# Layer-0 final layer norm of the GNN kernel: per-group scales on VectorE, row normalisation moved mostly to ScalarE, and x1 stores overlapped with the block loop

A Trainium2 kernel in raw Bass, reviewed for correctness before it was run.

## The reference

~~~python
import numpy as np
import jax
import jax.numpy as jnp
def _softmax(x, axis=-1):
    return jax.nn.softmax(x, axis=axis)
def _gelu(x):
    return jax.nn.gelu(x, approximate=True)
def _silu(x):
    return jax.nn.silu(x)
def _sigmoid(x):
    return jax.nn.sigmoid(x)
def _layernorm(x, axis=-1, eps=1e-05):
    m = jnp.mean(x, axis=axis, keepdims=True)
    v = jnp.var(x, axis=axis, keepdims=True)
    return (x - m) / jnp.sqrt(v + eps)
def _scatter_add(tgt, idx, src, axis=0):
    return tgt.at[idx].add(src)
def _segment_sum(src, seg, n):
    return jax.ops.segment_sum(src, seg, n)
kernel_name = 'mk_gnn_resnorm_d2_gnn_r8_f32ec6'
def setup_inputs(seed: int=0):
    np.random.seed(seed)
    _w = jnp.asarray
    def _rec_inputs():
        import jax
        import jax.numpy as jnp
        _gk = jax.random.key(seed)
        x = -0.0003713 + 1 * jax.random.normal(jax.random.fold_in(_gk, 1), (6250, 256), jnp.float32)
        _s = jax.random.randint(jax.random.fold_in(_gk, 2), (50000,), 0, 6250, jnp.int32)
        _d = jax.random.randint(jax.random.fold_in(_gk, 3), (50000,), 0, 6250, jnp.int32)
        _loop = jnp.arange(6250, dtype=jnp.int32)
        src = jnp.concatenate([_s, _d, _loop])
        dst = jnp.concatenate([_d, _s, _loop])
        _o = jnp.argsort(dst, stable=True)
        src = src[_o]
        dst = dst[_o]
        edge_weight1 = jax.random.uniform(jax.random.fold_in(_gk, 12), (106250, 1), jnp.float32, 0.0, 0.999998)
        return (x, src, dst, edge_weight1)
    x, src, dst, edge_weight1 = _rec_inputs()
    def _L0_gnn_setup():
        import jax, jax.numpy as jnp
        import numpy as np
        N_NODES = 6250
        DIM_H = 256
        N_EDGES = 100000
        LN_EPS = 1e-05
        def _layer_norm(x, g, b):
            mu = jnp.mean(x, axis=-1, keepdims=True)
            var = jnp.mean(jnp.square(x - mu), axis=-1, keepdims=True)
            return (x - mu) * jax.lax.rsqrt(var + LN_EPS) * g + b
        key = jax.random.key(seed)
        ks = jax.random.split(key, 12)
        d = DIM_H
        def lin(k, fan_in, fan_out):
            lim = 1.0 / np.sqrt(fan_in)
            kw, kb = jax.random.split(k)
            W = jax.random.uniform(kw, (fan_in, fan_out), jnp.float32, -lim, lim)
            b = jax.random.uniform(kb, (fan_out,), jnp.float32, -lim, lim)
            return (W, b)
        h = jax.random.normal(ks[0], (N_NODES, d), jnp.float32)
        e = jax.random.randint(ks[1], (2, N_EDGES), 0, N_NODES, jnp.int64)
        d2 = jax.random.uniform(ks[2], (N_EDGES, 1), jnp.float32)
        mW1, mb1 = lin(ks[3], 2 * d + 1, d)
        mW2, mb2 = lin(ks[4], d, d)
        ln_g = jnp.ones((d,), jnp.float32)
        ln_b = jnp.zeros((d,), jnp.float32)
        uW1, ub1 = lin(ks[5], 2 * d, d)
        uW2, ub2 = lin(ks[6], d, d)
        return {'h': h, 'e': e, 'd2': d2, 'mW1': mW1, 'mb1': mb1, 'ln_g': ln_g, 'ln_b': ln_b, 'mW2': mW2, 'mb2': mb2, 'uW1': uW1, 'ub1': ub1, 'uW2': uW2, 'ub2': ub2}
    _L0_gnn_all = _L0_gnn_setup()
    _L0_gnn_in = {k: v for k, v in _L0_gnn_all.items() if k in ('mW1', 'mb1', 'ln_g', 'ln_b', 'mW2', 'mb2', 'uW1', 'ub1', 'uW2', 'ub2')}
    del _L0_gnn_all
    def _L1_gnn_setup():
        import jax, jax.numpy as jnp
        import numpy as np
        DIM = 256
        HIDDEN = 256
        NUM_ENT = 25000
        NUM_TRI = 25000
        NUM_EDGES = 75000
        key = jax.random.key(seed)
        k1, k2, k3, k4, k5 = jax.random.split(key, 5)
        entity_emb = jax.random.normal(k1, (NUM_ENT, DIM), dtype=jnp.float32)
        src_idx = jax.random.randint(k2, (NUM_EDGES,), 0, NUM_ENT, dtype=jnp.int64)
        dst_idx = jax.random.randint(k3, (NUM_EDGES,), 0, NUM_TRI, dtype=jnp.int64)
        entity_triangle_index = jnp.stack([src_idx, dst_idx], axis=0)
        bound = 1.0 / np.sqrt(DIM)
        W = jax.random.uniform(k4, (HIDDEN, DIM), minval=-bound, maxval=bound, dtype=jnp.float32)
        b = jax.random.uniform(k5, (HIDDEN,), minval=-bound, maxval=bound, dtype=jnp.float32)
        return {'entity_emb': entity_emb, 'entity_triangle_index': entity_triangle_index, 'num_triangles': NUM_TRI, 'W': W, 'b': b}
    _L1_gnn_all = _L1_gnn_setup()
    _L1_gnn_in = {k: v for k, v in _L1_gnn_all.items() if k in ('W', 'b')}
    del _L1_gnn_all
    return {'x': x, 'src': src, 'dst': dst, 'edge_weight1': edge_weight1, 'L0_gnn_mW1': _L0_gnn_in['mW1'], 'L0_gnn_mb1': _L0_gnn_in['mb1'], 'L0_gnn_ln_g': _L0_gnn_in['ln_g'], 'L0_gnn_ln_b': _L0_gnn_in['ln_b'], 'L0_gnn_mW2': _L0_gnn_in['mW2'], 'L0_gnn_mb2': _L0_gnn_in['mb2'], 'L0_gnn_uW1': _L0_gnn_in['uW1'], 'L0_gnn_ub1': _L0_gnn_in['ub1'], 'L0_gnn_uW2': _L0_gnn_in['uW2'], 'L0_gnn_ub2': _L0_gnn_in['ub2'], 'L1_gnn_W': _L1_gnn_in['W'], 'L1_gnn_b': _L1_gnn_in['b']}
def reference(x, src, dst, edge_weight1, L0_gnn_mW1, L0_gnn_mb1, L0_gnn_ln_g, L0_gnn_ln_b, L0_gnn_mW2, L0_gnn_mb2, L0_gnn_uW1, L0_gnn_ub1, L0_gnn_uW2, L0_gnn_ub2, L1_gnn_W, L1_gnn_b):
    import jax
    import jax.numpy as jnp
    def _L0_gnn_ref(h, e, d2, mW1, mb1, ln_g, ln_b, mW2, mb2, uW1, ub1, uW2, ub2):
        import jax, jax.numpy as jnp
        import numpy as np
        N_NODES = 6250
        DIM_H = 256
        N_EDGES = 100000
        LN_EPS = 1e-05
        def _layer_norm(x, g, b):
            mu = jnp.mean(x, axis=-1, keepdims=True)
            var = jnp.mean(jnp.square(x - mu), axis=-1, keepdims=True)
            return (x - mu) * jax.lax.rsqrt(var + LN_EPS) * g + b
        ei, ej = (e[0], e[1])
        hi = h[ei]
        hj = h[ej]
        x = jnp.concatenate((hi, hj, d2), axis=-1)
        msg = jax.nn.silu(x @ mW1 + mb1)
        msg = _layer_norm(msg, ln_g, ln_b)
        msg = jax.nn.silu(msg @ mW2 + mb2)
        agg = jax.ops.segment_sum(msg, ei, num_segments=h.shape[0])
        y = jnp.concatenate((h, agg), axis=-1)
        y = jax.nn.silu(y @ uW1 + ub1) @ uW2 + ub2
        return h + y
    def _L1_gnn_ref(entity_emb, entity_triangle_index, num_triangles, W, b):
        import jax, jax.numpy as jnp
        import numpy as np
        DIM = 256
        HIDDEN = 256
        NUM_ENT = 25000
        NUM_TRI = 25000
        NUM_EDGES = 75000
        src_idx = entity_triangle_index[0]
        dst_idx = entity_triangle_index[1]
        msgs = entity_emb[src_idx]
        agg = jax.ops.segment_sum(msgs, dst_idx, num_segments=num_triangles)
        counts = jax.ops.segment_sum(jnp.ones((src_idx.shape[0],), dtype=entity_emb.dtype), dst_idx, num_segments=num_triangles)
        agg = jnp.where(counts[:, None] > 0, agg / jnp.maximum(counts, 1.0)[:, None], agg)
        tri_out = jax.nn.relu(agg @ W.T + b)
        return tri_out
    edge_index = jnp.stack([src, dst])
    x = _layernorm(x + _L0_gnn_ref(x, edge_index, edge_weight1, L0_gnn_mW1, L0_gnn_mb1, L0_gnn_ln_g, L0_gnn_ln_b, L0_gnn_mW2, L0_gnn_mb2, L0_gnn_uW1, L0_gnn_ub1, L0_gnn_uW2, L0_gnn_ub2), axis=-1)
    x = _layernorm(x + _L1_gnn_ref(x, edge_index, 6250, L1_gnn_W, L1_gnn_b), axis=-1)
    return x
_drawn_inputs = setup_inputs
def setup_inputs(seed=0):
    import zlib
    import numpy as np
    out = dict(_drawn_inputs(seed))
    spreads = {'L0_gnn_ln_g': (1.0, 0.2), 'L0_gnn_ln_b': (0.0, 0.1)}
    factors = {'edge_weight1': 43.935, 'L0_gnn_mb1': 3.034, 'L0_gnn_ub1': 8.0, 'L0_gnn_ub2': 3.058}
    for name, (base, spread) in spreads.items():
        noise = np.random.default_rng([zlib.crc32(name.encode()), seed]).standard_normal(out[name].shape)
        drawn = base * np.exp(spread * noise) if base else spread * noise
        out[name] = jnp.asarray(drawn.astype(out[name].dtype))
    for name, factor in factors.items():
        out[name] = (out[name] * factor).astype(out[name].dtype)
    return out
~~~

## The kernel before

This version passed the check below.

Parts that the change does not touch are left out, as marked.

~~~python
import concourse.bass as bass
from concourse import mybir
from contextlib import ExitStack
N = 6250
D = 256
E = 106250
P = 128
H = D // P
LN_EPS = 1e-5
QT = 4
TILES = -(-E // P)
CHUNKS = -(-TILES // P)
FULL = E // P
REST = E - FULL * P
NB = 125
BLOCKS = N // NB
QUADS = -(-(TILES + BLOCKS - 1) // QT)
VISITS = QUADS * QT
ROWS = N + NB
PAD = N
SUMROWS = 50 * P
TABLES = QT
PARTS = 3
CW = D + 1
ROUND = 1.5 * 2.0 ** 23
MAGIC = 0x5F3759DF
XSLOTS = 4
NEWTON = 3
NEWTON_OPS = 3 + 3 * NEWTON
TILE_QUADS = -(-TILES // QT)
RING = 64
RING_QUADS = RING // QT
WIDE = 8
BEHIND = BLOCKS - 1
LAG = -(-BEHIND // QT) + 1
LATER_RING = BEHIND + WIDE * QT
assert RING - BEHIND < 4 * QT and RING_QUADS == LAG + 2 and TILE_QUADS % WIDE == 0
assert BLOCKS * NB == N and SUMROWS >= N + P and REST > 0 and NB + PARTS == P and D == 256
def gnn(nc, x, src, dst, edge_w, mW1, mb1, ln_g, ln_b, mW2, mb2, uW1, ub1, uW2, ub2, W, b, out):
    f32, i32, bf16 = mybir.dt.float32, mybir.dt.int32, mybir.dt.bfloat16
    ALU = mybir.AluOpType
    ACT = mybir.ActivationFunctionType
    AX = mybir.AxisListType
    p_tab = nc.dram_tensor("p_tab", (ROWS, D), f32, kind="Internal").ap()
    rec_tab = nc.dram_tensor("rec_tab", (CHUNKS * P * P, 3), f32, kind="Internal").ap()
    x1_tab = nc.dram_tensor("x1_tab", (ROWS, D), f32, kind="Internal").ap()
    loc_tab = nc.dram_tensor("loc_tab", (1, VISITS * P), bf16, kind="Internal").ap()
    wgt_tab = nc.dram_tensor("wgt_tab", (PARTS, VISITS * P), bf16, kind="Internal").ap()
    sums = [nc.dram_tensor(f"sum_{r}", (SUMROWS, D), f32, kind="Internal").ap() for r in range(TABLES)]
    with ExitStack() as ctx:
        def sb(name, shape, dt=f32):
            return ctx.enter_context(nc.sbuf_tensor(name, shape, dt))
        def sem(name):
            return ctx.enter_context(nc.semaphore(name))
# ... lines 55 to 63 left out
        BIG_W = BLOCKS * PARTS * D // 2
        RING0_W = RING * D
        WORK_W = 10240
# ... lines 67 to 69 left out
        ROWS_W = BLOCKS * CW
        rows = arena[:, 0:ROWS_W].rearrange("p (j c) -> p j c", j=BLOCKS)
        ring = arena[:, ROWS_W:ROWS_W + LATER_RING * CW].rearrange("p (s c) -> p s c", s=LATER_RING)
        LATE = 31000
# ... lines 74 to 121 left out
        VCH = -(-VISITS // P)
# ... lines 123 to 178 left out
        W_ALL = CHUNKS * P
# ... lines 180 to 187 left out
        ps = ctx.enter_context(nc.psum_tensor("ps", [P, 8, 512], f32))
        PM, PZ, PP, PK = 0, 2, 4, 6
        def flat(ap):
            return ap.rearrange("p a b -> p (a b)")
        SPLIT = ((0, 112), (112, NB))
        GROUP = 10
        STORES = 32 * (BLOCKS // GROUP)
# ... lines 195 to 212 left out
        s_xrows, s_x1st, s_out, s_ones, s_padrows = (sem("s_xrows"), sem("s_x1st"), sem("s_out"), sem("s_ones"),
                                                     sem("s_padrows"))
        s_slots, s_esrct, s_esrc = sem("s_slots"), sem("s_esrct"), sem("s_esrc")
        s_vtr, s_wvis, s_vtab, s_late = sem("s_vtr"), sem("s_wvis"), sem("s_vtab"), sem("s_late")
        s_ring = [sem(f"s_ring{i}") for i in range(WIDE)]
        EDGE = [["gat0", "gat1", "gat2", "gat3", "loc0", "loc1", "wgt0", "wgt1", "hott", "keyt", "apart", "same", "dup", "dif", "sidx", "qexp", "pre",
                 "keys", "silu", "bst", "mom", "newt", "norm", "ztr", "zev", "mm", "msg", "ded", "tot", "added0", "added1", "added2", "added3"],
                ["hot", "agg", "acc"]]
        e = [{n: sem(f"e{l}_{n}") for n in EDGE[l]} for l in range(2)]
        BLOCK = ["load0", "load1", "xcopy", "half", "agg", "cnt", "cols", "colev", "hmm", "hpre", "hid", "hcols", "hcolev",
                 "omm", "oadd", "res", "stat", "mom", "newt", "norm"]
        k = [{n: sem(f"b{l}_{n}") for n in BLOCK} for l in range(2)]
        s_mean, s_biased, s_shift = sem("s_mean"), sem("s_biased"), sem("s_shift")
        s_norm1 = {n: sem(f"s_norm1_{n}") for n in ("dve", "act")}
        block = ctx.enter_context(nc.Block())
        def steps(eng, n, lag, step, ahead=0, by=2, slots=2, first=4):
            lo = max(first, (lag + 3) // by * by)
            hi = (n - ahead) // by * by
            for q in range(-ahead, lo):
                step(q, q % slots)
            with eng.Fori(lo // by, hi // by) as it:
                for k_ in range(by):
                    step(it * by + k_, k_ % slots)
            for q in range(hi, n + lag):
                step(q, q % slots)
        TAIL_QUADS = QUADS - TILE_QUADS
        TAIL = TAIL_QUADS + 1
        SHARE = BLOCKS - GROUP // 2
        def whole_blocks(j):
            return range(max(0, QT * j - 2), min(BLOCKS, QT * j + 2))
        assert QT * TILE_QUADS >= TILES + 1 and QT * TAIL_QUADS + 2 >= BLOCKS
        AHEAD = LAG + 2
        PLACES_AT, WTR_AT = 28, 8
        def message_loop(eng, step):
            hi = (TILE_QUADS - LAG) // 4 * 4
            for q in range(-AHEAD, 4):
                step(q, q % 4)
            with eng.Fori(1, hi // 4) as it:
                for k_ in range(4):
                    step(it * 4 + k_, k_)
            for q in range(hi, TILE_QUADS + 2):
                step(q, q % 4)
        def live(q, n):
            return not isinstance(q, int) or 0 <= q < n
        def half_count(q):
            return q // 2 + 1
        def later(q, n):
            return not isinstance(q, int) or q >= n
        def inverse_root(dve, v, w, sem_, at, beside=lambda i: None):
            nc.vector.tensor_scalar(w[2].bitcast(i32), v.bitcast(i32), 1, None, ALU.logical_shift_right)\
                .then_inc(sem_, 1)
            nc.vector.tensor_scalar(w[1], v, -0.5, None, ALU.mult).then_inc(sem_, 1)
            beside(0)
            dve.wait_ge(sem_, at + 1)
            nc.vector.tensor_scalar(w[3].bitcast(i32), w[2].bitcast(i32), -1.0, float(MAGIC), ALU.mult, ALU.add)\
                .then_inc(sem_, 1)
            beside(1)
            for i in range(NEWTON):
                dve.wait_ge(sem_, at + 3 + 3 * i)
                nc.vector.tensor_tensor(w[2], w[3], w[3], ALU.mult).then_inc(sem_, 1)
                beside(2 + 3 * i)
                dve.wait_ge(sem_, at + 4 + 3 * i)
                nc.vector.tensor_tensor(w[0], w[2], w[1], ALU.mult).then_inc(sem_, 1)
                beside(3 + 3 * i)
                dve.wait_ge(sem_, at + 5 + 3 * i)
                nc.vector.scalar_tensor_tensor(out=w[3], in0=w[0], scalar=1.5, in1=w[3], op0=ALU.add, op1=ALU.mult)\
                    .then_inc(sem_, 1)
                beside(4 + 3 * i)
        def zero_sums(eng, table):
            eng.dma_start(table.rearrange("(p a) d -> p a d", p=P),
                          zeros[:, :].unsqueeze(1).to_broadcast([P, SUMROWS // P, D])).then_inc(s_tables, 16)
        def visit_blocks(eng, q, regs):
            eng.load(regs, vblk[:, bass.ds(q * QT, QT)])
            return [eng.snap(reg, min_val=0, max_val=BLOCKS - 1) for reg in regs]
        def tiles_down(eng):
            eng.wait_ge(s_flag, 1)
            return eng.value_load(down_i[0:1, 0:1], min_val=0, max_val=TILES)
        @block.sync
        def _(sp):
# ... lines 292 to 303 left out
            for dest, row in ((w1cf[:, 0, :], mW1[2 * D:2 * D + 1, :]), (b1b[:, :], mb1), (b2f[:, 0, :], mb2)):
                row = row if len(row.shape) == 2 else row.rearrange("(a n) -> a n", a=1)
                sp.dma_start(dest, row.to_broadcast([P, D])).then_inc(s_weights, 16)
            for a, row in enumerate((ln_g, ln_b)):
                for h in range(H):
# ... lines 309 to 349 left out
            def store_places():
                sp.wait_ge(s_wvis, 5)
                whole = VISITS // P
                for held, row in ((locv, loc_tab[0, :]), *((wvis[:, i], wgt_tab[i, :]) for i in range(PARTS))):
                    row = row.rearrange("(v n) -> v n", n=P)
                    sp.dma_start(row[0:whole * P, :].rearrange("(c v) n -> v c n", v=P), held[:, 0:whole, :])\
                        .then_inc(s_vtab, 16)
                    sp.dma_start(row[whole * P:VISITS, :], held[0:VISITS - whole * P, whole, :]).then_inc(s_vtab, 16)
                sp.wait_ge(s_wpart, 5)
                sp.dma_start(big[NB:P, :, :, :].rearrange("p j k d -> p j (k d)"),
# ... lines 360 to 367 left out
            for g in range(BLOCKS // GROUP):
                for a, z in SPLIT:
                    sp.dma_start(rows[a:z, g * GROUP:(g + 1) * GROUP, 0:D], by_place(x, g)[a:z]).then_inc(s_xrows, 16)
            sp.wait_ge(e[0]["silu"], 2 * TILE_QUADS)
            for dest, arr in ((u1, uW1), (u2, uW2), (wl, W)):
                sp.dma_start(dest[:, :, :], arr.rearrange("(k p) d -> p k d", p=P)).then_inc(s_late, 16)
            for dest, row in ((ub1b, ub1), (ub2b, ub2), (blb, b)):
                sp.dma_start(dest[:, :], row.rearrange("(a n) -> a n", a=1).to_broadcast([P, D])).then_inc(s_late, 16)
            for u in range(QT):
                sp.wait_ge(e[0][f"added{u}"], 16 * TILE_QUADS)
            def load_0(q, par):
                if later(q, 2):
                    sp.wait_ge(k[0]["half"], q - 1)
                for r in range(TABLES):
                    sp.dma_start(blk[:, par, r, :], sums[r][bass.ds(q * NB, P), :]).then_inc(k[0][f"load{par}"], 16)
            steps(sp, BLOCKS, 0, load_0)
            def store(g, to, stored):
                for a, z in SPLIT:
                    sp.dma_start(by_place(to, g)[a:z], rows[a:z, g * GROUP:(g + 1) * GROUP, 0:D]).then_inc(stored, 16)
            for g in range(BLOCKS // GROUP):
                sp.wait_ge(k[0]["norm"], GROUP * (g + 1))
                store(g, x1_tab[0:N, :], s_x1st)
            sp.wait_ge(s_x1st, STORES)
            def load_1(q, par):
                if later(q, 2):
                    sp.wait_ge(k[1]["res"], q - 1)
                sp.dma_start(xin[:, par, :], x1_tab[bass.ds(q * NB, P), :]).then_inc(k[1][f"load{par}"], 16)
            for q in range(BLOCKS):
                load_1(q, q % 2)
                if q % GROUP == GROUP - 1 and q >= 3 * GROUP - 1:
                    g = q // GROUP - 2
                    sp.wait_ge(s_norm1["act"], GROUP * (g + 1))
                    store(g, out, s_out)
            sp.wait_ge(s_norm1["act"], BLOCKS - GROUP)
            store(BLOCKS // GROUP - 2, out, s_out)
            sp.wait_ge(s_norm1["act"], SHARE)
# ... lines 404 to 407 left out
        def _(pool):
            nc.gpsimd.memset(loaded[:, 0:2, CHUNKS - 1, :].bitcast(i32), PAD).then_inc(s_pad, 2)
            nc.gpsimd.memset(loaded[:, 2, CHUNKS - 1, :], 0.0).then_inc(s_pad, 1)
            nc.gpsimd.memset(zeros[:, :], 0.0).then_inc(s_zeroed, 1)
# ... lines 412 to 416 left out
            nc.gpsimd.memset(onesf[:, :], 1.0).then_inc(s_const, 1)
            nc.gpsimd.iota(trash_i[:, :], pattern=[[0, QT]], base=N, channel_multiplier=1).then_inc(s_constc, 1)
            nc.gpsimd.iota(tnum_i[:, :], pattern=[[P, CHUNKS]], base=0, channel_multiplier=1).then_inc(s_constc, 1)
            nc.gpsimd.iota(viota_i[:, :], pattern=[[1, VISITS]], base=0, channel_multiplier=0).then_inc(s_constc, 1)
            pool.wait_ge(s_constc, 7)
            for mat, op, fill, base in ((ident, ALU.not_equal, 1.0, 0), (lower, ALU.is_gt, 0.0, 0),
# ... lines 423 to 495 left out
            steps(pool, BLOCKS, 0, copy_x)
            pool.wait_ge(s_x1st, STORES)
            pool.wait_ge(s_tables, 16 * TABLES)
            pool.wait_ge(s_esrc, 1)
# ... lines 500 to 515 left out
        def _(pe):
# ... lines 517 to 536 left out
            HV = VISITS // 2
# ... lines 538 to 712 left out
            slot_regs = [pe.alloc_register(f"pe_slot{u}") for u in range(QT)]
            def aggregate(q, k_, beside=lambda u: None):
                par = k_ % 2
                pe.load(slot_regs, wslot[:, bass.ds(q * QT, QT)])
# ... lines 717 to 758 left out
            for j in range(TAIL):
                pe.wait_ge(e[1]["acc"], QT * (TILE_QUADS + j))
                own = list(whole_blocks(j))
                def beside(u):
                    if u < len(own):
                        block_1(own[u], own[u] % 2)
# ... lines 765 to 771 left out
        def _(ac):
# ... lines 773 to 798 left out
            def silu(q, par, v, rows_):
                if v == 0:
                    ac.wait_ge(s["pre"], QT * (q + LAG) if not isinstance(q, int) else QT * min(q + LAG, QUADS))
                    if later(q, 2):
                        ac.wait_ge(s["ztr"], 2 * (q - 1))
# ... lines 804 to 806 left out
            def compare(q, par):
# ... lines 808 to 811 left out
                for u in range(QT):
                    nc.scalar.activation(same[:, par, u, :], ps[:, PK, u * P:(u + 1) * P], ACT.Square,
                                         bias=key[:, par, u:u + 1], scale=-1.0).then_inc(s["apart"], 1)
                ac.wait_ge(s["apart"], QT * (q + 1))
                nc.scalar.activation(same[:, par, :, :], same[:, par, :, :], ACT.Relu, bias=onesf[:, 0:1], scale=-1.0)\
                    .then_inc(s["same"], 1)
            def norm_columns(q, par, h):
# ... lines 819 to 821 left out
                nc.scalar.activation(zt[:, par, h, :], ps[:, PZ + h, :], ACT.Identity,
                                     bias=gb[:, h, 1:2], scale=gb[:, h, 0:1]).then_inc(s["zev"], 1)
            def message(q, par):
                ac.wait_ge(s["mm"], q + 1)
# ... lines 826 to 859 left out
            t = k[0]
            def block_0(q, par):
                if live(q, BLOCKS):
                    ac.wait_ge(t["cols"], q + 1)
# ... lines 864 to 869 left out
                    ac.wait_ge(t["hpre"], q - 1)
                    if later(q - 2, 2):
                        ac.wait_ge(t["hcols"], q - 3)
                    nc.scalar.activation(hid[0:NB, par, :], hpre[0:NB, par, :], ACT.Silu).then_inc(t["hid"], 1)
                if live(q - 3, BLOCKS):
                    o = 1 - par
                    ac.wait_ge(t["hcols"], q - 2)
                    if later(q - 3, 2):
                        ac.wait_ge(t["omm"], q - 4)
                    nc.scalar.activation(hcol[:, o, :, 0:NB],
                                         ps[:, PP + o, 0:H * P].rearrange("p (h n) -> p h n", n=P)[:, :, 0:NB],
                                         ACT.Copy).then_inc(t["hcolev"], 1)
            steps(ac, BLOCKS, 3, block_0, by=4)
            t = k[1]
            def columns_1(q, par):
                ac.wait_ge(t["cols"], q + 1)
                if later(q, 2):
                    ac.wait_ge(t["omm"], q - 1)
                nc.scalar.activation(col[:, par, 0:H, 0:NB],
                                     ps[:, PP + par, 0:H * P].rearrange("p (h n) -> p h n", h=H)[:, :, 0:NB],
                                     ACT.Copy).then_inc(t["colev"], 1)
            def mean(q, par):
                ac.wait_ge(t["cnt"], 2 * ((q + 2) // QT + 1))
                ac.wait_ge(t["omm"], q + 1)
                if later(q, 2):
                    ac.wait_ge(s_biased, q - 1)
                nc.scalar.activation(hpre[0:NB, par, :], ps[0:NB, PK + par, 0:D], ACT.Identity,
                                     scale=cnt[:, 1, q:q + 1]).then_inc(s_mean, 1)
            def normalise_rows(q):
                if q % GROUP == 0:
                    ac.wait_ge(s_shift, q // GROUP + 1)
                nc.scalar.activation(rows[0:NB, q, 0:D], rows[0:NB, q, 0:D], ACT.Identity,
                                     bias=shiftb[:, q:q + 1], scale=nwb[:, 3, q:q + 1]).then_inc(s_norm1["act"], 1)
            BEHIND_ROWS = GROUP + 8
            for q in range(BLOCKS + BEHIND_ROWS):
# ... lines 905 to 911 left out
        def _(dve):
            dve.wait_ge(s_edges, 16 * 9)
            nc.vector.tensor_copy(ends[:, :, :, :], loaded[:, 0:2].bitcast(i32)).then_inc(s_ends, 1)
            dve.wait_ge(s_ends, 1)
            dve.wait_ge(s_const, 10)
            def find_ranges(sems_, at):
                ends_, tile, prev, range_ = sems_
                nc.vector.tensor_reduce(out=thi[:, 0, :], in_=ends[:, 1], axis=AX.X, op=ALU.min).then_inc(tile, 1)
                nc.vector.tensor_reduce(out=thi[:, 1, :], in_=ends[:, 1], axis=AX.X, op=ALU.max).then_inc(tile, 1)
                dve.wait_ge(tile, 2)
                nc.vector.tensor_scalar(thi[:, 0:2, :], thi[:, 0:2, :], 1.0 / NB, (NB - 1) / (2.0 * NB),
                                        ALU.mult, ALU.subtract).then_inc(tile, 1)
                dve.wait_ge(tile, 3)
                nc.vector.tensor_scalar(thi[:, 0:2, :], thi[:, 0:2, :], ROUND, None, ALU.add).then_inc(ends_, 1)
                dve.wait_ge(ends_, at + 1)
                nc.vector.tensor_scalar(thi[:, 2:4, :], thi[:, 0:2, :], ROUND, float(BLOCKS - 1), ALU.subtract, ALU.min)\
                    .then_inc(tile, 1)
# ... lines 929 to 942 left out
            with dve.If(tiles_down(dve) > 0):
# ... lines 944 to 948 left out
                dve.wait_ge(f_back, 2)
                nc.vector.tensor_scalar(f_blk, f_blk, ROUND, None, ALU.subtract).then_inc(f_back, 1)
                nc.vector.memset(f_run[:, :], 0.0).then_inc(f_back, 1)
                nc.vector.memset(f_pos, 0.0).then_inc(f_back, 1)
# ... lines 953 to 957 left out
                SEQ = 1 + 2 * len(shifts) + 5
# ... lines 959 to 987 left out
                find_ranges((f_ends, f_tile, f_prev, f_range), 3)
            def split(first, rest, parts, sem_):
                left = [first, *rest]
                yield nc.vector.tensor_copy(parts[0], first).then_inc(sem_, 1)
                for i in range(PARTS - 1):
                    dve.wait_ge(sem_, 2 * i + 1)
                    yield nc.vector.tensor_tensor(left[i + 1], left[i], parts[i], ALU.subtract).then_inc(sem_, 1)
                    dve.wait_ge(sem_, 2 * i + 2)
                    yield nc.vector.tensor_copy(parts[i + 1], left[i + 1]).then_inc(sem_, 1)
            def weight_rows():
                dve.wait_ge(s_weights, 16 * 9)
# ... lines 999 to 1012 left out
            HV = VISITS // 2
            def edge_parts():
# ... lines 1015 to 1017 left out
                dve.wait_ge(s_epart, 2)
                nc.vector.tensor_tensor(dparts[:, 1], dval, dparts[:, 0], ALU.subtract).then_inc(s_epart, 1)
                nc.vector.tensor_tensor(wleft[:, :, :], wval, wparts[:, 0], ALU.subtract).then_inc(s_epart, 1)
                dve.wait_ge(s_epart, 4)
                nc.vector.tensor_copy(wparts[:, 1], wleft[:, :, :]).then_inc(s_epart, 1)
                dve.wait_ge(s_epart, 5)
                nc.vector.tensor_tensor(wparts[:, 2], wleft[:, :, :], wparts[:, 1], ALU.subtract).then_inc(s_epart, 1)
            for c in range(CHUNKS):
                if c >= 2:
# ... lines 1027 to 1054 left out
            def visit_tables():
# ... lines 1056 to 1084 left out
                dve.wait_ge(s_blk, 2)
                yield nc.vector.tensor_tensor(viota[:, :], viota[:, :], vdst[:, :], ALU.subtract).then_inc(s_slots, 1)
                dve.wait_ge(s_slots, 1)
                yield nc.vector.tensor_scalar(wrest[:, 0, :], viota[:, :], 1.0 / RING, (RING - 1) / (2.0 * RING),
                                              ALU.mult, ALU.subtract).then_inc(s_slots, 1)
                dve.wait_ge(s_slots, 2)
                yield nc.vector.tensor_scalar(wrest[:, 0, :], wrest[:, 0, :], ROUND, None, ALU.add).then_inc(s_slots, 1)
                dve.wait_ge(s_slots, 3)
                yield nc.vector.tensor_scalar(wrest[:, 0, :], wrest[:, 0, :], ROUND, None, ALU.subtract)\
# ... lines 1094 to 1102 left out
                dve.wait_ge(s_slots, 6)
                yield nc.vector.tensor_scalar(wrest[:, 0, :], wrest[:, 0, :], ROUND, None, ALU.add).then_inc(s_slots, 1)
                dve.wait_ge(s_slots, 7)
                yield nc.vector.tensor_scalar(wrest[:, 0, :], wrest[:, 0, :], ROUND, None, ALU.subtract)\
# ... lines 1107 to 1112 left out
            def pq_step(q, par):
                if live(q, BLOCKS):
# ... lines 1115 to 1121 left out
                    nc.vector.tensor_tensor(qres[:, par, :], ps[0:NB, PM + par, D:2 * D],
                                            big[0:NB, bass.ds(q, 1), 0, :].rearrange("p a d -> p (a d)"),
                                            ALU.subtract).then_inc(s_qr, 1)
                if live(q - 1, BLOCKS):
                    o = 1 - par
                    dve.wait_ge(s_q2, q)
                    nc.vector.tensor_tensor(big[0:NB, bass.ds(q - 1, 1), 2, :].rearrange("p a d -> p (a d)"),
                                            qres[:, o, :], big[0:NB, bass.ds(q - 1, 1), 1, :]
                                            .rearrange("p a d -> p (a d)"), ALU.subtract).then_inc(s_q3, 1)
                if isinstance(q, int):
                    next(visits_, None)
# ... lines 1133 to 1151 left out
            def add_in(v, k_):
# ... lines 1153 to 1156 left out
                for u in range(QT):
# ... lines 1158 to 1162 left out
                    nc.vector.tensor_tensor(row, ps[:, PP + u // 2, u % 2 * D:(u % 2 + 1) * D], row, ALU.add)\
                        .then_inc(s["pre"], 1)
            def norm(q, par, beside):
                for u in range(QT):
                    if u % 2 == 0:
# ... lines 1168 to 1172 left out
                m = mom[:, par]
                nc.vector.tensor_tensor(m[:, 0], bst[:, par, :, 1], bst[:, par, :, 4], ALU.subtract).then_inc(s["mom"], 1)
                nc.vector.tensor_tensor(m[:, 1], bst[:, par, :, 1], bst[:, par, :, 4], ALU.add).then_inc(s["mom"], 1)
                nc.vector.tensor_tensor(m[:, 2], bst[:, par, :, 2], bst[:, par, :, 5], ALU.add).then_inc(s["mom"], 1)
# ... lines 1177 to 1179 left out
                dve.wait_ge(s["mom"], 7 * q + 3)
                nc.vector.tensor_scalar(m[:, 2], m[:, 2], 1.0 / D, LN_EPS, ALU.mult, ALU.add).then_inc(s["mom"], 1)
                nc.vector.tensor_scalar(m[:, 4], m[:, 1], 0.5, None, ALU.mult).then_inc(s["mom"], 1)
                beside(3)
# ... lines 1184 to 1187 left out
                inverse_root(dve, m[:, 3], [nwt[:, par, i] for i in range(4)], s["newt"], q * NEWTON_OPS,
                             lambda i: beside(i + 5))
                dve.wait_ge(s["newt"], (q + 1) * NEWTON_OPS)
                for u in range(QT):
                    last = nc.vector.tensor_scalar(act[:, par, u, :], act[:, par, u, :], m[:, 4, u:u + 1],
                                                   nwt[:, par, 3, u:u + 1], ALU.subtract, ALU.mult)
                last.then_inc(s["norm"], 1)
            def count_before(q, par, u):
                if u == 0:
# ... lines 1197 to 1223 left out
            def step_0(q, k_):
                par = k_ % 2
                o = 1 - par
                def beside(i):
                    if live(q - 1, TILE_QUADS):
                        if i == 0:
# ... lines 1230 to 1245 left out
                    norm(q, par, beside)
                else:
                    for i in range(5 + 2 + 3 * NEWTON):
                        beside(i)
            message_loop(dve, step_0)
            dve.wait_ge(s_late, 16 * 6)
            def hidden(q, par):
                dve.wait_ge(t["hmm"], q + 1)
                if later(q, 2):
                    dve.wait_ge(t["hid"], q - 1)
                nc.vector.tensor_tensor(hpre[0:NB, par, :], ps[0:NB, PM + par, 0:D], ub1b[0:NB, :], ALU.add)\
                    .then_inc(t["hpre"], 1)
            def result(q, par, l):
                row = rows[0:NB, bass.ds(q, 1), 0:D].rearrange("p a d -> p (a d)")
                if l == 0:
                    dve.wait_ge(t["omm"], q + 1)
                    nc.vector.tensor_tensor(hpre2[0:NB, par, :], ps[0:NB, PK, par * D:(par + 1) * D], ub2b[0:NB, :],
                                            ALU.add).then_inc(t["oadd"], 1)
                    dve.wait_ge(t["oadd"], q + 1)
                    dve.wait_ge(t["xcopy"], q + 1)
                    nc.vector.scalar_tensor_tensor(out=row, in0=row, scalar=2.0, in1=hpre2[0:NB, par, :],
                                                   op0=ALU.mult, op1=ALU.add).then_inc(t["res"], 1)
                else:
                    dve.wait_ge(s_biased, q + 1)
                    dve.wait_ge(t[f"load{par}"], half_count(q) * 16)
                    nc.vector.scalar_tensor_tensor(out=row, in0=hpre2[0:NB, par, :], scalar=0.0, in1=xin[0:NB, par, :],
                                                   op0=ALU.max, op1=ALU.add).then_inc(t["res"], 1)
                dve.wait_ge(t["res"], q + 1)
                dve.sem_inc(s_turn_dve, 1)
                nc.vector.bn_stats(bstb[:, bass.ds(q, 1), :].rearrange("p a d -> p (a d)"), row).then_inc(t["stat"], 1)
            def block_scales():
                dve.wait_ge(t["stat"], BLOCKS)
                nc.vector.tensor_tensor(momb[:, 0], bstb[:, :, 1], bstb[:, :, 4], ALU.subtract).then_inc(t["mom"], 1)
                nc.vector.tensor_tensor(momb[:, 1], bstb[:, :, 1], bstb[:, :, 4], ALU.add).then_inc(t["mom"], 1)
                nc.vector.tensor_tensor(momb[:, 2], bstb[:, :, 2], bstb[:, :, 5], ALU.add).then_inc(t["mom"], 1)
                dve.wait_ge(t["mom"], 3)
                nc.vector.scalar_tensor_tensor(out=momb[:, 0], in0=momb[:, 0], scalar=0.25, in1=momb[:, 0],
                                               op0=ALU.mult, op1=ALU.mult).then_inc(t["mom"], 1)
                nc.vector.tensor_scalar(momb[:, 1], momb[:, 1], 0.5, None, ALU.mult).then_inc(t["mom"], 1)
                nc.vector.tensor_scalar(momb[:, 2], momb[:, 2], 1.0 / D, LN_EPS, ALU.mult, ALU.add)\
                    .then_inc(t["mom"], 1)
                dve.wait_ge(t["mom"], 6)
                nc.vector.tensor_tensor(momb[:, 2], momb[:, 2], momb[:, 0], ALU.add).then_inc(t["mom"], 1)
                dve.wait_ge(t["mom"], 7)
                inverse_root(dve, momb[:, 2], [nwb[:, i] for i in range(4)], t["newt"], 0)
                dve.wait_ge(t["newt"], NEWTON_OPS)
            def normalise(q, done):
                row = rows[0:NB, bass.ds(q, 1), 0:D].rearrange("p a d -> p (a d)")
                nc.vector.tensor_scalar(row, row, momb[:, 1, bass.ds(q, 1)], nwb[:, 3, bass.ds(q, 1)],
                                        ALU.subtract, ALU.mult).then_inc(done, 1)
            t = k[0]
            def add_tables(q, par):
                dve.wait_ge(t[f"load{par}"], half_count(q) * (16 * TABLES))
                nc.vector.tensor_tensor(half[0:NB, par, :, :], blk[0:NB, par, 0:2, :], blk[0:NB, par, 2:4, :], ALU.add)\
                    .then_inc(t["half"], 1)
                dve.wait_ge(t["half"], q + 1)
                if later(q, 2):
                    dve.wait_ge(t["cols"], q - 1)
                nc.vector.tensor_tensor(agg[0:NB, par, :], half[0:NB, par, 0, :], half[0:NB, par, 1, :], ALU.add)\
                    .then_inc(t["agg"], 1)
            def block_0(q, par):
                if live(q, BLOCKS):
                    add_tables(q, par)
                if live(q - 2, BLOCKS):
                    hidden(q - 2, par)
                if live(q - 5, BLOCKS):
                    result(q - 5, 1 - par, 0)
            steps(dve, BLOCKS, 5, block_0, by=4)
            block_scales()
            with dve.Fori(0, BLOCKS // GROUP) as g:
                for j in range(GROUP):
                    normalise(g * GROUP + j, t["norm"])
            s = e[1]
            nc.vector.memset(ring[:, :, D:CW], 1.0).then_inc(s_ones, 1)
            def clear_rows():
                dve.wait_ge(s_x1st, STORES)
                nc.vector.memset(rows[0:NB, :, 0:CW], 0.0).then_inc(s_ones, 1)
                dve.wait_ge(s_ones, 2)
            def one_hot_1(q, par):
                if later(q, 2):
                    dve.wait_ge(s["agg"], QT * (q - 1))
                    dve.sem_inc(s_turn_dve, 1)
                for u in range(QT):
                    last = nc.vector.tensor_scalar(same1[:, par, u, :], nodes[:, :], vloc[:, bass.ds(q * QT + u, 1)],
                                                   None, ALU.is_equal)
                last.then_inc(s["hot"], 1)
            block_regs = [dve.alloc_register(f"dve_block{u}") for u in range(QT)]
            def accumulate(q, par, beside=lambda u: None):
                to = visit_blocks(dve, q, block_regs)
                for u in range(QT):
                    row = rows[0:NB, bass.ds(to[u], 1), 0:CW].rearrange("p a d -> p (a d)")
                    dve.wait_ge(s["agg"], q * QT + u + 1)
                    if u > 0 or later(q, 1):
                        dve.wait_ge(s["acc"], q * QT + u)
                    nc.vector.tensor_tensor(row, ps[0:NB, u, 0:CW], row, ALU.add).then_inc(s["acc"], 1)
                    beside(u)
            def step_1(q, par):
# ... lines 1343 to 1345 left out
                    clear_rows()
                if live(q, TILE_QUADS):
                    accumulate(q, par)
            steps(dve, TILE_QUADS, 0, step_1, ahead=1, by=4)
            t = k[1]
            def counts(j):
                own = whole_blocks(j)
                a, z = own[0], own[-1] + 1
                dve.wait_ge(s["acc"], QT * (TILE_QUADS + j))
                nc.vector.tensor_scalar(cnt[:, 0, a:z], rows[0:NB, a:z, D], 1.0, None, ALU.max).then_inc(t["cnt"], 1)
                dve.wait_ge(t["cnt"], 2 * j + 1)
                nc.vector.reciprocal(cnt[:, 1, a:z], cnt[:, 0, a:z]).then_inc(t["cnt"], 1)
            def group_scales(g):
                own = slice(g * GROUP, (g + 1) * GROUP)
                m, n = 7 * g, g * NEWTON_OPS
                dve.wait_ge(t["stat"], (g + 1) * GROUP)
                nc.vector.tensor_tensor(momb[:, 0, own], bstb[:, own, 1], bstb[:, own, 4], ALU.subtract)\
                    .then_inc(t["mom"], 1)
                nc.vector.tensor_tensor(momb[:, 1, own], bstb[:, own, 1], bstb[:, own, 4], ALU.add)\
                    .then_inc(t["mom"], 1)
                nc.vector.tensor_tensor(momb[:, 2, own], bstb[:, own, 2], bstb[:, own, 5], ALU.add)\
                    .then_inc(t["mom"], 1)
                dve.wait_ge(t["mom"], m + 3)
                nc.vector.scalar_tensor_tensor(out=momb[:, 0, own], in0=momb[:, 0, own], scalar=0.25,
                                               in1=momb[:, 0, own], op0=ALU.mult, op1=ALU.mult).then_inc(t["mom"], 1)
                nc.vector.tensor_scalar(momb[:, 1, own], momb[:, 1, own], 0.5, None, ALU.mult).then_inc(t["mom"], 1)
                nc.vector.tensor_scalar(momb[:, 2, own], momb[:, 2, own], 1.0 / D, LN_EPS, ALU.mult, ALU.add)\
                    .then_inc(t["mom"], 1)
                dve.wait_ge(t["mom"], m + 6)
                nc.vector.tensor_tensor(momb[:, 2, own], momb[:, 2, own], momb[:, 0, own], ALU.add)\
                    .then_inc(t["mom"], 1)
                dve.wait_ge(t["mom"], m + 7)
                inverse_root(dve, momb[:, 2, own], [nwb[:, i, own] for i in range(4)], t["newt"], n)
                dve.wait_ge(t["newt"], n + NEWTON_OPS)
                nc.vector.scalar_tensor_tensor(out=shiftb[:, own], in0=momb[:, 1, own], scalar=-1.0, in1=nwb[:, 3, own],
                                               op0=ALU.mult, op1=ALU.mult).then_inc(s_shift, 1)
            def whole_row(q):
                result(q, q % 2, 1)
                if q % GROUP == GROUP - 1:
                    group_scales(q // GROUP)
            for j in range(TAIL + 1):
                if j < TAIL:
                    counts(j)
                before = list(whole_blocks(j - 1)) if j > 0 else []
                if j < TAIL_QUADS:
                    if j + 1 < TAIL_QUADS:
                        one_hot_1(TILE_QUADS + j + 1, (j + 1) % 2)
                    accumulate(TILE_QUADS + j, j % 2, lambda u: whole_row(before[u]) if u < len(before) else None)
                else:
                    for q in before:
                        whole_row(q)
            for q in range(SHARE, BLOCKS):
                normalise(q, s_norm1["dve"])
_INS = ["x", "src", "dst", "edge_weight1", "L0_gnn_mW1", "L0_gnn_mb1", "L0_gnn_ln_g", "L0_gnn_ln_b", "L0_gnn_mW2",
        "L0_gnn_mb2", "L0_gnn_uW1", "L0_gnn_ub1", "L0_gnn_uW2", "L0_gnn_ub2", "L1_gnn_W", "L1_gnn_b"]
def kernel(**inputs):
# ... lines 1402 to 1407 left out
    for name in _INS:
        a = _np.ascontiguousarray(inputs[name])
        arrays[f"in_{name}_dram"] = a
        args.append(nc.dram_tensor(f"in_{name}_dram", a.shape, _mybir.dt.from_np(a.dtype), kind="ExternalInput").ap())
    args.append(nc.dram_tensor("out_0_dram", (N, D), _mybir.dt.float32, kind="ExternalOutput").ap())
# ... lines 1413 to 1416 left out
~~~

## The change

The layer-0 layer norm used to run after the whole block loop: one scale computation over all 50 blocks, 50 VectorE row normalisations, then the stores. The new version handles groups of ten blocks. VectorE threads the 20 small scale instructions of the previous group between its block instructions, ScalarE normalises rows two groups behind, and the sync queue stores a finished group while later blocks are still loading. At the end, the last group has its rows shared between ScalarE and VectorE.

~~~diff
--- before.py
+++ after.py
@@ -221,8 +221,9 @@
         e = [{n: sem(f"e{l}_{n}") for n in EDGE[l]} for l in range(2)]
         BLOCK = ["load0", "load1", "xcopy", "half", "agg", "cnt", "cols", "colev", "hmm", "hpre", "hid", "hcols", "hcolev",
                  "omm", "oadd", "res", "stat", "mom", "newt", "norm"]
         k = [{n: sem(f"b{l}_{n}") for n in BLOCK} for l in range(2)]
+        s_scaled, s_lastnorm = sem("s_scaled"), sem("s_lastnorm")
         s_mean, s_biased, s_shift = sem("s_mean"), sem("s_biased"), sem("s_shift")
         s_norm1 = {n: sem(f"s_norm1_{n}") for n in ("dve", "act")}
         block = ctx.enter_context(nc.Block())
         def steps(eng, n, lag, step, ahead=0, by=2, slots=2, first=4):
@@ -240,8 +241,18 @@
         SHARE = BLOCKS - GROUP // 2
         def whole_blocks(j):
             return range(max(0, QT * j - 2), min(BLOCKS, QT * j + 2))
         assert QT * TILE_QUADS >= TILES + 1 and QT * TAIL_QUADS + 2 >= BLOCKS
+        GROUPS = BLOCKS // GROUP
+        LAST_ACT = GROUP // 2
+        def group_loop(eng, lag, step):
+            for q in range(2 * GROUP):
+                step(q, q % GROUP, q // GROUP)
+            with eng.Fori(2, GROUPS) as g:
+                for j in range(GROUP):
+                    step(g * GROUP + j, j, g)
+            for j in range(lag):
+                step(BLOCKS + j, j, GROUPS)
         AHEAD = LAG + 2
         PLACES_AT, WTR_AT = 28, 8
         def message_loop(eng, step):
             hi = (TILE_QUADS - LAG) // 4 * 4
@@ -379,15 +390,32 @@
                 if later(q, 2):
                     sp.wait_ge(k[0]["half"], q - 1)
                 for r in range(TABLES):
                     sp.dma_start(blk[:, par, r, :], sums[r][bass.ds(q * NB, P), :]).then_inc(k[0][f"load{par}"], 16)
-            steps(sp, BLOCKS, 0, load_0)
             def store(g, to, stored):
                 for a, z in SPLIT:
                     sp.dma_start(by_place(to, g)[a:z], rows[a:z, g * GROUP:(g + 1) * GROUP, 0:D]).then_inc(stored, 16)
-            for g in range(BLOCKS // GROUP):
-                sp.wait_ge(k[0]["norm"], GROUP * (g + 1))
-                store(g, x1_tab[0:N, :], s_x1st)
+            def store_x1(g):
+                base = g * GROUP
+                for a, z in SPLIT:
+                    sp.dma_start(x1_tab[bass.ds(base * NB, GROUP * NB), :].rearrange("(j p) d -> p j d", p=NB)[a:z],
+                                 rows[a:z, bass.ds(base, GROUP), 0:D]).then_inc(s_x1st, 16)
+            def load_and_store(q, j, g):
+                load_0(q, j % 2)
+                if j == GROUP // 2 and not (isinstance(g, int) and g < 3):
+                    sp.wait_ge(k[0]["norm"], (g - 2) * GROUP)
+                    store_x1(g - 3)
+            for q in range(3 * GROUP):
+                load_and_store(q, q % GROUP, q // GROUP)
+            with sp.Fori(3, GROUPS) as g:
+                for j in range(GROUP):
+                    load_and_store(g * GROUP + j, j, g)
+            for g in range(GROUPS - 3, GROUPS - 1):
+                sp.wait_ge(k[0]["norm"], (g + 1) * GROUP)
+                store_x1(g)
+            sp.wait_ge(k[0]["norm"], (GROUPS - 1) * GROUP + LAST_ACT)
+            sp.wait_ge(s_lastnorm, GROUP - LAST_ACT)
+            store_x1(GROUPS - 1)
             sp.wait_ge(s_x1st, STORES)
             def load_1(q, par):
                 if later(q, 2):
                     sp.wait_ge(k[1]["res"], q - 1)
@@ -878,9 +906,23 @@
                         ac.wait_ge(t["omm"], q - 4)
                     nc.scalar.activation(hcol[:, o, :, 0:NB],
                                          ps[:, PP + o, 0:H * P].rearrange("p (h n) -> p h n", n=P)[:, :, 0:NB],
                                          ACT.Copy).then_inc(t["hcolev"], 1)
-            steps(ac, BLOCKS, 3, block_0, by=4)
+            def normalise_0(q):
+                row = rows[0:NB, bass.ds(q, 1), 0:D].rearrange("p a d -> p (a d)")
+                nc.scalar.activation(row, row, ACT.Identity, bias=shiftb[:, bass.ds(q, 1)],
+                                     scale=nwb[:, 3, bass.ds(q, 1)]).then_inc(t["norm"], 1)
+            def block_and_row(q, j, g):
+                block_0(q, j % 2)
+                if not (isinstance(g, int) and g < 2):
+                    if j == 0:
+                        ac.wait_ge(s_scaled, g - 1)
+                        ac.sem_inc(s_turn_act, 1)
+                    normalise_0((g - 2) * GROUP + j)
+            group_loop(ac, GROUP, block_and_row)
+            ac.wait_ge(s_scaled, GROUPS)
+            for q in range(BLOCKS - GROUP, BLOCKS - GROUP + LAST_ACT):
+                normalise_0(q)
             t = k[1]
             def columns_1(q, par):
                 ac.wait_ge(t["cols"], q + 1)
                 if later(q, 2):
@@ -1254,15 +1296,16 @@
                 if later(q, 2):
                     dve.wait_ge(t["hid"], q - 1)
                 nc.vector.tensor_tensor(hpre[0:NB, par, :], ps[0:NB, PM + par, 0:D], ub1b[0:NB, :], ALU.add)\
                     .then_inc(t["hpre"], 1)
-            def result(q, par, l):
+            def result(q, par, l, beside=lambda: None):
                 row = rows[0:NB, bass.ds(q, 1), 0:D].rearrange("p a d -> p (a d)")
                 if l == 0:
                     dve.wait_ge(t["omm"], q + 1)
                     nc.vector.tensor_tensor(hpre2[0:NB, par, :], ps[0:NB, PK, par * D:(par + 1) * D], ub2b[0:NB, :],
                                             ALU.add).then_inc(t["oadd"], 1)
                     dve.wait_ge(t["oadd"], q + 1)
+                    beside()
                     dve.wait_ge(t["xcopy"], q + 1)
                     nc.vector.scalar_tensor_tensor(out=row, in0=row, scalar=2.0, in1=hpre2[0:NB, par, :],
                                                    op0=ALU.mult, op1=ALU.add).then_inc(t["res"], 1)
                 else:
@@ -1272,24 +1315,49 @@
                                                    op0=ALU.max, op1=ALU.add).then_inc(t["res"], 1)
                 dve.wait_ge(t["res"], q + 1)
                 dve.sem_inc(s_turn_dve, 1)
                 nc.vector.bn_stats(bstb[:, bass.ds(q, 1), :].rearrange("p a d -> p (a d)"), row).then_inc(t["stat"], 1)
-            def block_scales():
-                dve.wait_ge(t["stat"], BLOCKS)
-                nc.vector.tensor_tensor(momb[:, 0], bstb[:, :, 1], bstb[:, :, 4], ALU.subtract).then_inc(t["mom"], 1)
-                nc.vector.tensor_tensor(momb[:, 1], bstb[:, :, 1], bstb[:, :, 4], ALU.add).then_inc(t["mom"], 1)
-                nc.vector.tensor_tensor(momb[:, 2], bstb[:, :, 2], bstb[:, :, 5], ALU.add).then_inc(t["mom"], 1)
-                dve.wait_ge(t["mom"], 3)
-                nc.vector.scalar_tensor_tensor(out=momb[:, 0], in0=momb[:, 0], scalar=0.25, in1=momb[:, 0],
-                                               op0=ALU.mult, op1=ALU.mult).then_inc(t["mom"], 1)
-                nc.vector.tensor_scalar(momb[:, 1], momb[:, 1], 0.5, None, ALU.mult).then_inc(t["mom"], 1)
-                nc.vector.tensor_scalar(momb[:, 2], momb[:, 2], 1.0 / D, LN_EPS, ALU.mult, ALU.add)\
+            def inverse_root_steps(v, w, sem_, at):
+                yield nc.vector.tensor_scalar(w[2].bitcast(i32), v.bitcast(i32), 1, None, ALU.logical_shift_right)\
+                    .then_inc(sem_, 1)
+                yield nc.vector.tensor_scalar(w[1], v, -0.5, None, ALU.mult).then_inc(sem_, 1)
+                dve.wait_ge(sem_, at + 1)
+                yield nc.vector.tensor_scalar(w[3].bitcast(i32), w[2].bitcast(i32), -1.0, float(MAGIC), ALU.mult, ALU.add)\
+                    .then_inc(sem_, 1)
+                for i in range(NEWTON):
+                    dve.wait_ge(sem_, at + 3 + 3 * i)
+                    yield nc.vector.tensor_tensor(w[2], w[3], w[3], ALU.mult).then_inc(sem_, 1)
+                    dve.wait_ge(sem_, at + 4 + 3 * i)
+                    yield nc.vector.tensor_tensor(w[0], w[2], w[1], ALU.mult).then_inc(sem_, 1)
+                    dve.wait_ge(sem_, at + 5 + 3 * i)
+                    yield nc.vector.scalar_tensor_tensor(out=w[3], in0=w[0], scalar=1.5, in1=w[3], op0=ALU.add,
+                                                         op1=ALU.mult).then_inc(sem_, 1)
+            def group_scale_steps(t, g, own, scaled):
+                m, n = 7 * g, g * NEWTON_OPS
+                dve.wait_ge(t["stat"], (g + 1) * GROUP)
+                yield nc.vector.tensor_tensor(momb[:, 0, own], bstb[:, own, 1], bstb[:, own, 4], ALU.subtract)\
                     .then_inc(t["mom"], 1)
-                dve.wait_ge(t["mom"], 6)
-                nc.vector.tensor_tensor(momb[:, 2], momb[:, 2], momb[:, 0], ALU.add).then_inc(t["mom"], 1)
-                dve.wait_ge(t["mom"], 7)
-                inverse_root(dve, momb[:, 2], [nwb[:, i] for i in range(4)], t["newt"], 0)
-                dve.wait_ge(t["newt"], NEWTON_OPS)
+                yield nc.vector.tensor_tensor(momb[:, 1, own], bstb[:, own, 1], bstb[:, own, 4], ALU.add)\
+                    .then_inc(t["mom"], 1)
+                yield nc.vector.tensor_tensor(momb[:, 2, own], bstb[:, own, 2], bstb[:, own, 5], ALU.add)\
+                    .then_inc(t["mom"], 1)
+                dve.wait_ge(t["mom"], m + 3)
+                yield nc.vector.scalar_tensor_tensor(out=momb[:, 0, own], in0=momb[:, 0, own], scalar=0.25,
+                                                     in1=momb[:, 0, own], op0=ALU.mult, op1=ALU.mult)\
+                    .then_inc(t["mom"], 1)
+                yield nc.vector.tensor_scalar(momb[:, 1, own], momb[:, 1, own], 0.5, None, ALU.mult)\
+                    .then_inc(t["mom"], 1)
+                yield nc.vector.tensor_scalar(momb[:, 2, own], momb[:, 2, own], 1.0 / D, LN_EPS, ALU.mult, ALU.add)\
+                    .then_inc(t["mom"], 1)
+                dve.wait_ge(t["mom"], m + 6)
+                yield nc.vector.tensor_tensor(momb[:, 2, own], momb[:, 2, own], momb[:, 0, own], ALU.add)\
+                    .then_inc(t["mom"], 1)
+                dve.wait_ge(t["mom"], m + 7)
+                yield from inverse_root_steps(momb[:, 2, own], [nwb[:, i, own] for i in range(4)], t["newt"], n)
+                dve.wait_ge(t["newt"], n + NEWTON_OPS)
+                yield nc.vector.scalar_tensor_tensor(out=shiftb[:, own], in0=momb[:, 1, own], scalar=-1.0,
+                                                     in1=nwb[:, 3, own], op0=ALU.mult, op1=ALU.mult)\
+                    .then_inc(scaled, 1)
             def normalise(q, done):
                 row = rows[0:NB, bass.ds(q, 1), 0:D].rearrange("p a d -> p (a d)")
                 nc.vector.tensor_scalar(row, row, momb[:, 1, bass.ds(q, 1)], nwb[:, 3, bass.ds(q, 1)],
                                         ALU.subtract, ALU.mult).then_inc(done, 1)
@@ -1302,20 +1370,30 @@
                 if later(q, 2):
                     dve.wait_ge(t["cols"], q - 1)
                 nc.vector.tensor_tensor(agg[0:NB, par, :], half[0:NB, par, 0, :], half[0:NB, par, 1, :], ALU.add)\
                     .then_inc(t["agg"], 1)
-            def block_0(q, par):
+            AFTER = 5
+            scales = [iter(())]
+            def block_and_scales(q, j, g):
+                late = not (isinstance(g, int) and g < 1)
+                if late and j == AFTER:
+                    scales[0] = group_scale_steps(t, g - 1, bass.ds((g - 1) * GROUP, GROUP), s_scaled)
                 if live(q, BLOCKS):
-                    add_tables(q, par)
+                    add_tables(q, j % 2)
+                next(scales[0], None)
                 if live(q - 2, BLOCKS):
-                    hidden(q - 2, par)
+                    hidden(q - 2, j % 2)
+                next(scales[0], None)
                 if live(q - 5, BLOCKS):
-                    result(q - 5, 1 - par, 0)
-            steps(dve, BLOCKS, 5, block_0, by=4)
-            block_scales()
-            with dve.Fori(0, BLOCKS // GROUP) as g:
-                for j in range(GROUP):
-                    normalise(g * GROUP + j, t["norm"])
+                    result(q - 5, 1 - j % 2, 0, lambda: next(scales[0], None))
+                next(scales[0], None)
+                if j == GROUP - 1:
+                    assert next(scales[0], None) is None
+            group_loop(dve, AFTER, block_and_scales)
+            for _ in group_scale_steps(t, GROUPS - 1, slice(BLOCKS - GROUP, BLOCKS), s_scaled):
+                pass
+            for q in range(BLOCKS - GROUP + LAST_ACT, BLOCKS):
+                normalise(q, s_lastnorm)
             s = e[1]
             nc.vector.memset(ring[:, :, D:CW], 1.0).then_inc(s_ones, 1)
             def clear_rows():
                 dve.wait_ge(s_x1st, STORES)
@@ -1354,36 +1432,14 @@
                 dve.wait_ge(s["acc"], QT * (TILE_QUADS + j))
                 nc.vector.tensor_scalar(cnt[:, 0, a:z], rows[0:NB, a:z, D], 1.0, None, ALU.max).then_inc(t["cnt"], 1)
                 dve.wait_ge(t["cnt"], 2 * j + 1)
                 nc.vector.reciprocal(cnt[:, 1, a:z], cnt[:, 0, a:z]).then_inc(t["cnt"], 1)
-            def group_scales(g):
-                own = slice(g * GROUP, (g + 1) * GROUP)
-                m, n = 7 * g, g * NEWTON_OPS
-                dve.wait_ge(t["stat"], (g + 1) * GROUP)
-                nc.vector.tensor_tensor(momb[:, 0, own], bstb[:, own, 1], bstb[:, own, 4], ALU.subtract)\
-                    .then_inc(t["mom"], 1)
-                nc.vector.tensor_tensor(momb[:, 1, own], bstb[:, own, 1], bstb[:, own, 4], ALU.add)\
-                    .then_inc(t["mom"], 1)
-                nc.vector.tensor_tensor(momb[:, 2, own], bstb[:, own, 2], bstb[:, own, 5], ALU.add)\
-                    .then_inc(t["mom"], 1)
-                dve.wait_ge(t["mom"], m + 3)
-                nc.vector.scalar_tensor_tensor(out=momb[:, 0, own], in0=momb[:, 0, own], scalar=0.25,
-                                               in1=momb[:, 0, own], op0=ALU.mult, op1=ALU.mult).then_inc(t["mom"], 1)
-                nc.vector.tensor_scalar(momb[:, 1, own], momb[:, 1, own], 0.5, None, ALU.mult).then_inc(t["mom"], 1)
-                nc.vector.tensor_scalar(momb[:, 2, own], momb[:, 2, own], 1.0 / D, LN_EPS, ALU.mult, ALU.add)\
-                    .then_inc(t["mom"], 1)
-                dve.wait_ge(t["mom"], m + 6)
-                nc.vector.tensor_tensor(momb[:, 2, own], momb[:, 2, own], momb[:, 0, own], ALU.add)\
-                    .then_inc(t["mom"], 1)
-                dve.wait_ge(t["mom"], m + 7)
-                inverse_root(dve, momb[:, 2, own], [nwb[:, i, own] for i in range(4)], t["newt"], n)
-                dve.wait_ge(t["newt"], n + NEWTON_OPS)
-                nc.vector.scalar_tensor_tensor(out=shiftb[:, own], in0=momb[:, 1, own], scalar=-1.0, in1=nwb[:, 3, own],
-                                               op0=ALU.mult, op1=ALU.mult).then_inc(s_shift, 1)
             def whole_row(q):
                 result(q, q % 2, 1)
                 if q % GROUP == GROUP - 1:
-                    group_scales(q // GROUP)
+                    g = q // GROUP
+                    for _ in group_scale_steps(t, g, slice(g * GROUP, (g + 1) * GROUP), s_shift):
+                        pass
             for j in range(TAIL + 1):
                 if j < TAIL:
                     counts(j)
                 before = list(whole_blocks(j - 1)) if j > 0 else []
~~~

## The check

The check is the build for the chip, then a run in the instruction-level simulator with its race detector on. The run must end, and the outputs must be finite and agree with the reference within bounds. The ways it can end:

A. it passes
B. a data race: two accesses to the same memory (SBUF, PSUM or DRAM) that nothing orders, a PSUM bank conflict among them
C. a semaphore race: a wait that different increments can meet, or an increment or clear that is not ordered with a wait and can change what the wait sees
D. deadlock or hang: instructions wait on each other for ever, whether the build finds the cycle, the simulator stops, or the run times out
E. NaN or inf turns up in an output or on the way
F. wrong values: finite, but they differ from the reference by more than the check allows
G. a read of memory that was never written or still holds another tile's data, or an access out of bounds
H. the build refuses the kernel: no space, an operand or instruction that the hardware rules do not allow, or a check of the builder such as low-precision accumulation
I. the chip stops the program with an error

## The review, before the run

**Generator length.** `group_scale_steps` yields 3 + 3 + 1, then 12 from `inverse_root_steps`, then 1 for `shiftb`: 20 in all. `block_and_scales` calls `next` four times a step, one of them inside `result`. The generator starts at `j == AFTER`, so j = 5..9 gives 5 × 4 = 20. `live(q - 5, BLOCKS)` holds on all those steps, so `beside` always runs. The `assert next(scales[0], None) is None` then holds, including in group 0 with `iter(())`. No generator crosses a loop edge.

**Scale inputs.** Group g-1's last row is handled at j = 4, because q - 5 = 10g - 1. The first scale step at j = 5 waits for `stat` at 10g. `mom` advances 7 per group and `newt` 12, matching `m = 7 * g` and `n = g * NEWTON_OPS`. Every dependent pair has its own wait. That matters because the Trainium skill's VectorE page says program order alone does not make a same-engine read-after-write safe.

**`shiftb` and `nwb` to ScalarE.** `shiftb` is written after a wait for `n + NEWTON_OPS`, and its increment of `s_scaled` therefore covers `nwb` too. ScalarE waits `s_scaled` at g - 1 before rows (g-2)·10..+9: 1, 2, 3 in the loop, 4 in the tail, then `GROUPS` = 5. VectorE supplies 4 inside the loop and 1 after it.

**`rows`.** VectorE writes a row in `result` after `xcopy`. `bn_stats` on that row has finished before `s_scaled` rises. ScalarE normalises 0..44 (40 in `group_loop`, 5 after) and VectorE 45..49. Concurrent accesses touch different row columns.

**Stores.** SP waits `norm` at 10 and 20 in the loop, then 30 and 40. The last group waits 45 plus `s_lastnorm` 5. Only ScalarE increments `norm`, and only VectorE increments `s_lastnorm`. Five stores × 32 = 160 = `STORES`. The `(j p) d -> p j d` view gives row (10g + j)·125 + p, the required block-and-partition order.

**Deadlock.** ScalarE step 10g runs `block_0` first, which already needs VectorE step 10g. The scale ends at step 10g - 1, so the new wait adds no cycle. SP stops after load 35 for `norm` 10, which comes at ScalarE step 29. It stops after load 45 for `norm` 20, at step 39. Neither needs a load that SP has yet to issue.

**Parity and trips.** `GROUP` is even, so `j % 2` is the parity of q for `blk`, `load0` and `load1`. `half_count`, the `half` wait and `1 - j % 2` for q - 5 are unchanged in meaning. The VectorE tail q = 50..54 finishes `hidden(49)` and `result(49)`. The ScalarE tail q = 50..59 finishes `hcolev` and rows 30..39.

**Reuse by layer 1.** VectorE may set `ring` and early one-hots while ScalarE still normalises. Those buffers coexist with `rows`, `nwb` and `shiftb` in layer 1, so they should not alias. `clear_rows` and the gathers wait for all x1 stores, which wait for both normalising engines. Layer 1's later overwrites of scale buffers are therefore ordered. `t` is passed to the generator, so rebinding it to `k[1]` is harmless.

**Numerics.** x·r + (-mean·r) on ScalarE is the form layer 1 already used.

**Least trusted.** Some allocations are out of sight. `shiftb`, `momb` and `nwb` now live during the layer-0 block loop, so an alias with a layer-0 work buffer would race. An unseen wait on `k[0]["norm"]` for 50 would hang, since it now reaches 45. The definition of `s_turn_act` is also unseen. Dynamic slices with `bitcast`, and dynamic ScalarE bias and scale pointers, are new here. VectorE already uses dynamic pointer scalars and rearranged dynamic slices, and nothing shown contradicts the new forms.

Chances: A 0.83, B 0.05, C 0.02, D 0.03, E 0.005, F 0.02, G 0.01, H 0.03, I 0.005.

Forecast: A

## The result

The version passed the check. It also gave the right result on a Trainium2 chip.

## Which parts matter

Each of these was run through the same check:

- the change without its part at lines 387 to 882 (from `for g in range(BLOCKS // GROUP):`) of the kernel before: deadlocked ("DeadlockException: Deadlock detected! / simulate(): machine quiescent with 20 timeline(s) still parked — deadlock: /   core 0 I-15791: parked on DeviceAcquire { device: Engine { engine: PE, component: WAIT_STAGE }, role: OTHER, parts: DeviceParts { mask: 65535, mode: 0 } }")
- the change without its part at lines 1358 to 1385 (from `def group_scales(g):`) of the kernel before: passed the check

## Why

**Scale program against the block loop.** `group_scale_steps` yields 20 instructions: 7 for the moments, 12 from `inverse_root_steps`, and 1 for `shiftb`. `block_and_scales` makes four `next` calls per step. Starting at `j == AFTER`, the steps j = 5 to 9 make exactly 20. `assert next(scales[0], None) is None` refuses a shortfall when the kernel is built, so no generator crosses a `Fori` edge.

The start point is also right for the data. With the scales of group g-1 starting at q = 10g + 5, the last row of that group, 10g - 1, passed `result(q - 5, ...)` one step earlier. So `dve.wait_ge(t["stat"], (g + 1) * GROUP)` asks only for statistics already issued. Creating the generator at j = 4 would put that wait right after `add_tables`, before the `bn_stats` that satisfies it in the same queue. VectorE would then wait for an instruction behind it (not run).

**Scales to ScalarE.** Only VectorE raises `s_scaled`, once per group, after `dve.wait_ge(t["newt"], n + NEWTON_OPS)`. One increment therefore covers both `shiftb` and `nwb[:, 3]`. ScalarE's `ac.wait_ge(s_scaled, g - 1)` asks for 1, 2 and 3 in the loop, 4 in the tail, and then `GROUPS` = 5. Statistics read the raw row before that increment, so ScalarE cannot overwrite a row that `bn_stats` still needs. Without the wait for `GROUPS`, nothing shown would stop ScalarE from reading the last group's scales before VectorE writes them (not run).

**Rows to stores.** `norm` now has one producer, ScalarE, which normalises rows in ascending order: 0 to 44, for 45 increments. VectorE does rows 45 to 49 on `s_lastnorm`. SP waits for 10 and 20 in its loop, 30 and 40 after it, then 45 together with `sp.wait_ge(s_lastnorm, GROUP - LAST_ACT)`. Separate semaphores keep each wait tied to known rows. A final wait for `norm` at 50 would never be met (not run). Five stores of 32 make 160, which is `STORES`.

**No cycle with the loads.** SP pauses after load 35 for `norm` at 10. ScalarE reaches that at step 29, and at step 39 it reaches 20, which SP's pause after load 45 waits for. Those steps need only loads already issued.

**What the runs with a part left out decide.** With the lines 387 to 882 part removed, SP keeps the old loop and ScalarE never calls `normalise_0`. The part starts at line 387, so the deletion of `steps(sp, BLOCKS, 0, load_0)` at line 383 stays in that run: nothing calls `load_0`, and VectorE waits in `add_tables` for loads that are never issued. SP stands at `sp.wait_ge(k[0]["norm"], GROUP * (g + 1))`. The VectorE program has replaced its `normalise(g * GROUP + j, t["norm"])` loop, so nothing raises `norm`. Either gap is enough for a deadlock, and the run does not separate them. The message prints only a PE timeline among 20 parked, so both gaps are read from the code. The SP and ScalarE halves must come with the VectorE half.

With the lines 1358 to 1385 part removed, layer 1 keeps `group_scales` and the check passes. Its instructions, waits and counts match the generator version, so that part is a refactor.

**Not settled.** The allocations of `momb`, `nwb` and `shiftb` are not visible. The clean race-detector run is the evidence that no alias with a layer-0 buffer raced in that run. What the added `ac.sem_inc(s_turn_act, 1)` is for cannot be told from the visible lines. No run shows whether the change is faster.

## On a chip

The version also gave the right result on a Trainium2 chip, so correctness is not left open for that run. A simulator pass alone would not prove engine timing on silicon; the Trainium skill's VectorE page reports stale same-engine reads there without a semaphore, and here the dependent scale steps carry waits in the code. Nothing shown covers repeated chip runs or measured speed.

## The review in hindsight

The forecast was right. The deciding work was the count of 20 yields against `next` calls in steps j = 5 to 9, and the table of `norm` and `s_scaled` increments against every wait. The note that only ScalarE now raises `norm` fits the deadlocked run, where SP's old wait has no producer, but that run does not single it out, since the calls of `load_0` are missing there too.

One step was thinner than it needed to be. The claim that `ring` and the rows "should not alias" was argued from their coexistence in layer 1. The printed lines settle it directly: `rows = arena[:, 0:ROWS_W]` and `ring = arena[:, ROWS_W:ROWS_W + LATER_RING * CW]` are adjacent, disjoint ranges. The doubts about `shiftb`, `momb`, `nwb` and `s_turn_act` concerned lines that are left out, and leaving some chance there was fair.

## What to carry to other kernels

When a phase moves from one engine to another, list each semaphore it raised, name the new producer, and recount every wait on it. In the run with the SP and ScalarE part left out, which deadlocked, nothing raised `norm` and nothing issued the block loads. When instructions are threaded between others on one queue, check that each wait is satisfied by something issued earlier in that queue or by another engine that can still advance. An assert that the threaded sequence is exhausted before the loop edge turns a shortfall of steps into a build-time failure.
